# A change to a kernel

A Trainium2 kernel in raw Bass. Each change is traced through the code before it is run; then its result is given, and at the end why.

## The inputs

From the reference program:

~~~python
kernel_name = 'mk_decoder_postln_d1_seqx_r8_e54a5b'
~~~

The reference program's inputs, by name, type and shape:

~~~text
x: float32 [128, 64, 128]
ctx_1024: float32 [128, 64, 128]
L0_attn_W_in: float32 [512, 128]
L0_attn_conv_w: float32 [256, 4]
L0_attn_conv_b: float32 [256]
L0_attn_W_xp: float32 [40, 256]
L0_attn_W_dt: float32 [256, 8]
L0_attn_b_dt: float32 [256]
L0_attn_A_log: float32 [256, 16]
L0_attn_D: float32 [256]
L0_attn_W_out: float32 [128, 256]
L0_xattn_wq_w: float32 [128, 128]
L0_xattn_wq_b: float32 [128]
L0_xattn_wk_w: float32 [128, 128]
L0_xattn_wk_b: float32 [128]
L0_xattn_wv_w: float32 [128, 128]
L0_xattn_wv_b: float32 [128]
L0_xattn_wo_w: float32 [128, 128]
L0_xattn_wo_b: float32 [128]
L0_ffn_router_w: float32 [8, 128]
L0_ffn_fc1_w: float32 [8, 512, 128]
L0_ffn_fc1_b: float32 [8, 512]
L0_ffn_fc2_w: float32 [8, 128, 512]
L0_ffn_fc2_b: float32 [8, 128]
~~~

## The kernel

This version passes the check below. Parts that the changes do not touch are left out, as marked.

~~~python
from contextlib import ExitStack
import concourse.bass as bass
from concourse import mybir
BATCH, SEQ, D = 128, 64, 128
E_IN, NSTATE, NCONV, DTR = 256, 16, 4, 8
HEADS, DH = 16, 8
NEXP, HID = 8, 512
P = 128
TOK = 512
CHUNKS = BATCH * SEQ // TOK
NB = TOK // SEQ
NT = TOK // P
HALVES = E_IN // P
HB4 = HID // P
SLOTS = NSTATE
EPS = 1e-5
START = {"F": 0, "S": 1, "A": 2, "M": 3, "O": 4}
COLS = {}
_n = 0
for _name, _w in [("conv_w", HALVES * NCONV), ("conv_b", HALVES), ("b_dt", HALVES), ("skip_d", HALVES),
                  ("a_log", HALVES * NSTATE), ("bq", 1), ("bk", 1), ("bv", 1), ("b1", NEXP * HB4),
                  ("router", NEXP), ("group_mask", 4), ("head_mask", 4), ("half_mask", 2),
                  ("ident", P), ("w_dt_rows", E_IN), ("select", 32),
                  ("tie_order", NEXP), ("w_xp", HALVES * 104), ("w_in", 2 * E_IN), ("w_out", HALVES * D),
                  ("wq", D), ("wk", D), ("wv", D), ("wo", D)]:
# ... lines 26 to 32 left out
HIDDEN_SLOTS = {0: 0, 1: 4, 4: 8, 5: 12, 8: 16, 9: 20, 12: 24, 13: 28}
PROJECT_SLOTS = {2: 0, 3: 1, 6: 2, 7: 3, 10: 4, 11: 5, 14: 6, 15: 7}
UNITS = NSTATE * HALVES
ADDS = UNITS - HALVES
DECAY_RING, SCAN_RING = 8, 4
# ... lines 38 to 44 stand in the diff
NF = 5
def decoder_layer(nc, x_t, x_tok, ctx_t, params, w1, w2, out):
    F32, F32R, BF16 = mybir.dt.float32, mybir.dt.float32r, mybir.dt.bfloat16
    ALU, ACT, AX = mybir.AluOpType, mybir.ActivationFunctionType, mybir.AxisListType
    ctx = ExitStack()
    with ctx:
# ... lines 51 to 54 left out
        def sem(name):
            return ctx.enter_context(nc.semaphore(name))
# ... lines 57 to 60 left out
        select_bf = sb("select_bf", [96, 32], BF16)
# ... lines 62 to 66 left out
        xt = sb("xt", [P, 2, TOK])
        dt = sb("dt", [P, 2, HALVES, TOK])
        du = sb("du", [P, 2, HALVES, TOK])
        xc = sb("xc", [P, 2, HALVES, TOK])
        bc3 = sb("bc3", [96, 2, TOK], BF16)
        low = sb("low", [P, TOK])
        dt_low, comb_t = low[96:96 + DTR, :], low[0:NEXP, :]
        gz = sb("gz", [P, HALVES, TOK])
        decay = sb("decay", [P, DECAY_RING, TOK])
        state = sb("state", [P, SCAN_RING, TOK])
        c_all = sb("c_all", [P, 2, TOK])
        prod = sb("prod", [P, HALVES, TOK])
        ysum = sb("ysum", [P, 2, HALVES, TOK])
        xtok = sb("xtok", [P, NT, D])
        ctxs = sb("ctxs", [P, TOK])
        x1 = sb("x1", [P, NT, D])
        x1t = sb("x1t", [P, TOK])
# ... lines 84 to 88 left out
        att = sb("att", [P, NT, D])
        mx = sb("mx", [P, 2, 8])
        rden = sb("rden", [P, HEADS])
        x2 = sb("x2", [P, NT, D])
# ... lines 93 to 101 left out
        acc = sb("acc", [P, NT, D])
        obuf = att
        rl = sb("rl", [P, 4, NT, NEXP])
        rm = sb("rm", [P, 6, NT])
        comb = sb("comb", [P, NT, NEXP])
        ones_row = x2t[0:1, 0:P]
        def pc(name, a=0, b=None, rows=P, row0=0):
            lo, hi = COLS[name]
            return par[row0:row0 + rows, lo + a:(hi if b is None else lo + b)]
        ident = pc("ident")
        b_ps, c_ps, f_ps, y_ps = pb("b_ps"), pb("c_ps"), pb("f_ps"), pb("y_ps")
# ... lines 113 to 115 left out
        xt_in, ctx_in, xtok_in, stored = sem("xt_in"), sem("ctx_in"), sem("xtok_in"), sem("stored")
        setup = {n: sem("setup_" + n) for n in ("dve", "act", "pe", "pool")}
        xproj_done = sem("f_ps_filled")
        x_in_done = sem("x_in_copied")
        conv_done = sem("conv_step")
        silu_done = sem("silu_done")
        dtlow_done = sem("dt_low_copied")
        split_done = sem("bc_split_step")
        sp_parts = sem("softplus_parts")
        sp_exp = sem("softplus_exp")
        sp_ln = sem("softplus_ln")
        dt_done = sem("dt_done")
        du_done = sem("du_done")
        b_ready = sem("b_ready")
# ... lines 130 to 136 stand in the diff
        prod_done = sem("prod_done")
        add_done = sem("product_added")
        gate_step = sem("gate_step")
        a_filled = sem("a_ps_filled")
        k_done, v_done, x1t_done = sem("k_done"), sem("v_done"), sem("x1t_done")
# ... lines 142 to 148 left out
        att_done = sem("att_done")
        att_t_done = sem("att_t_done")
        ln_step = [sem(f"ln{i + 1}_step") for i in range(3)]
        ln_rstd = [sem(f"ln{i + 1}_rstd") for i in range(3)]
        ln_out = [sem(f"ln{i + 1}_out") for i in range(3)]
        x1_biased = sem("x1_biased")
# ... lines 155 to 158 left out
        y_filled = sem("y_ps_filled")
        route_step = sem("route_step")
        route_exp = sem("route_exp")
        combt_done = sem("comb_t_done")
        acc_done = sem("acc_done")
        def at(chunk, per, k):
            v = chunk * per + k
            return max(v, 0) if isinstance(v, int) else v
        acc_order = ["e0", "e1", "b2"] + [f"e{e}" for e in range(2, NEXP)]
        LN_STEPS = [NT + 8, NT + 8, NT + 7]
# ... lines 169 to 181 left out
        def a_reader(name):
            return A_READ[a_before(name)][0]
        def a_read(c, name):
            _, per, k = A_READ[a_before(name)]
            return at(c, per, k if A_ORDER.index(name) >= 2 else k - per)
        def a_count(c, name):
            return at(c, NA, A_ORDER.index(name) + 1)
        def a_bank(name):
            return a_ps[A_ORDER.index(name) % 2]
# ... lines 191 to 196 left out
        def y_count(c, name):
            return at(c, NY, Y_ORDER.index(name) + 1)
# ... lines 199 to 246 left out
        def _(pe):
# ... lines 248 to 253 left out
            def hidden(c, units):
                for u in units:
                    pe.wait_ge(gelu_done, at(c, HID_UNITS, u - 1))
                    w_hi, w_lo = w1_hi[:, u * P:(u + 1) * P], w1_lo[:, u * P:(u + 1) * P]
                    pe.matmul(h_ps[u % 2][:], w_hi, x2t_hi[:], start=True, stop=False)
                    pe.matmul(h_ps[u % 2][:], w_lo, x2t_hi[:], start=False, stop=False)
                    if u == 0:
                        pe.wait_ge(x2t_lo_done, at(c, 1, 1))
                    pe.matmul(h_ps[u % 2][:], w_hi, x2t_lo[:], start=False, stop=True).then_inc(h_ready, 1)
            def project(c, e):
                name = f"e{e}"
                pe.wait_ge(y_reader(name), y_read(c, name))
                pe.wait_ge(gelu_done, at(c, HID_UNITS, HB4 * (e + 1)))
                for t in range(NT):
                    for j in range(HB4):
                        u = HB4 * e + j
                        mm = pe.matmul(y_ps[:, t * P:(t + 1) * P], hid[:, u % HID_RING, t * P:(t + 1) * P],
                                       w2s[:, u * D:(u + 1) * D], start=j == 0, stop=j == HB4 - 1)
                mm.then_inc(y_filled, 1)
# ... lines 273 to 286 left out
            def probs_transposed(c, t):
                pe.wait_ge(exp_done, at(c, NT, t + 1))
                for u in range(2):
                    name = f"pt{t}{u}"
                    pe.wait_ge(a_reader(name), a_read(c, name))
                    for k in range(4):
                        hp = 4 * u + k
                        mm = pe.transpose(a_bank(name)[:, k * P:(k + 1) * P],
                                          probs[:, t % 2, hp * P:(hp + 1) * P], ident)
                    mm.then_inc(a_filled, 1)
            def values(c, t):
# ... lines 298 to 302 left out
                for hp in range(8):
                    for s in range(2):
                        mm = pe.matmul(f_ps[s * SEQ:(s + 1) * SEQ, hp * 18:(hp + 1) * 18],
# ... lines 306 to 308 left out
            def q_proj(c, half):
                name = f"q{half}"
                pe.wait_ge(a_reader(name), a_read(c, name))
                if half == 0:
                    pe.wait_ge(x1t_done, at(c, 1, 1))
                pe.matmul(a_bank(name)[:, 0:256], pc("wq"), x1t[:, half * 256:(half + 1) * 256],
                          start=True, stop=True).then_inc(a_filled, 1)
            def v_proj(c, v):
                name = f"v{v}"
                pe.wait_ge(a_reader(name), a_read(c, name))
                for k in range(4):
                    b = 4 * v + k
                    for r in range(2):
                        mm = pe.matmul(a_bank(name)[r * SEQ:(r + 1) * SEQ, k * P:(k + 1) * P],
                                       ctxs[:, b * SEQ:(b + 1) * SEQ], pc("wv"), start=True, stop=True)
                mm.then_inc(a_filled, 1)
            def dt_proj(F, h):
                if h == 0:
                    pe.wait_ge(split_done, at(F, 5, 2))
                    pe.wait_ge(dtlow_done, at(F, 1, 1))
                else:
# ... lines 330 to 350 stand in the diff
                            for h in range(HALVES):
                                if h == 0:
                                    pe.wait_ge(sp_parts, at(F, 4, 0))
                                    pe.wait_ge(att_done, at(F - 2, 4, 0))
                                else:
                                    pe.wait_ge(x_in_done, at(F, 2, 1))
                                pe.matmul(f_ps[:], pc("w_in", h * P, (h + 1) * P), xt[:, p, :],
# ... lines 358 to 371 stand in the diff
                            pe.wait_ge(a_reader("k"), a_read(A, "k"))
                            pe.matmul(a_bank("k")[:], pc("wk"), ctxs[:], start=True, stop=True)\
# ... lines 374 to 405 stand in the diff
                            for t in range(NT):
                                pe.wait_ge(ln_out[1], at(M, 4, t + 1))
                                mm = pe.transpose(y_ps[:, t * P:(t + 1) * P], x2[:, t, :], ident)
                            mm.then_inc(y_filled, 1)
                            pe.wait_ge(x2t_done, at(M, 1, 1))
                            pe.wait_ge(x2t_hi_done, at(M, 1, 1))
                            for t in range(NT):
                                mm = pe.matmul(y_ps[:, t * NEXP:(t + 1) * NEXP], x2t[:, t * P:(t + 1) * P],
                                               pc("router"), start=True, stop=True)
                            mm.then_inc(y_filled, 1)
                        if s == 5:
                            pe.wait_ge(y_reader("comb"), y_read(M, "comb"))
                            pe.wait_ge(route_step, at(M, 19, 19))
                            for t in range(NT):
                                mm = pe.transpose(y_ps[0:NEXP, t * P:(t + 1) * P], comb[:, t, :], ident)
                            mm.then_inc(y_filled, 1)
                        if s == 6:
                            pe.wait_ge(y_reader("b2"), y_read(M, "b2"))
                            pe.wait_ge(combt_done, at(M, 1, 1))
                            for t in range(NT):
# ... lines 426 to 435 stand in the diff
                            pe.wait_ge(gate_step, at(A, 4, 4))
                            for t in range(NT):
                                for h in range(HALVES):
                                    mm = pe.matmul(a_bank("out")[:, t * P:(t + 1) * P],
# ... lines 440 to 483 stand in the diff
        @block.scalar
        def _(act):
            act.wait_ge(par_in, 16)
            act.activation(neg_a[:], pc("a_log"), ACT.Exp).then_inc(setup["act"], 1)
            act.wait_ge(setup["pe"], 1)
            act.activation(bo[:], f_ps[:, 0:D], ACT.Copy).then_inc(setup["act"], 1)
# ... lines 490 to 492 left out
            def decays(S, p, n):
                for h in range(HALVES):
                    u = 2 * n + h
                    act.wait_ge(scan_done, at(S, UNITS, u - DECAY_RING + 1))
                    if u == 0:
                        act.wait_ge(dt_done, at(S, 2, 2))
                    act.activation(per_seq(decay[:, u % DECAY_RING, :])[:, :, 1:],
# ... lines 500 to 510 left out
            def q_parts(A, half):
                act.wait_ge(a_filled, a_count(A, f"q{half}"))
                for g in range(4):
                    act.activation(qm[:, g, :], a_bank(f"q{half}")[:, 0:256], ACT.Identity,
                                   scale=qscale[:, 2 * g:2 * g + 1], bias=qscale[:, 2 * g + 1:2 * g + 2])\
                        .then_inc(q_done, 1)
            def exp_probs(A, t):
                act.wait_ge(shift_done, at(A, 8, 2 * t + 2))
                act.activation(probs[:, t % 2, :], probs[:, t % 2, :], ACT.Exp).then_inc(exp_done, 1)
            def pt_copies(A, t):
                for u in range(2):
                    name = f"pt{t}{u}"
                    act.wait_ge(a_filled, a_count(A, name))
                    act.activation(probs_t[:, 4 * u:4 * u + 4, :], a_bank(name)[:].rearrange("p (k q) -> p k q", k=4),
                                   ACT.Copy).then_inc(pt_done, 1)
            def v_parts(A, v):
                act.wait_ge(a_filled, a_count(A, f"v{v}"))
                src = a_bank(f"v{v}")[:].rearrange("p (b k r d) -> p (b k) r d", b=4, k=8, r=2)
                dst = vv[:, 32 * v:32 * v + 32, :].rearrange("p k (r d) -> p k r d", r=2)
                for r in range(2):
                    act.activation(dst[:, :, r, 0:DH], src[:, :, r, :], ACT.Copy,
                                   scale=pc("half_mask", r, r + 1)).then_inc(v_done, 1)
            def softplus_parts(F, p, h):
                act.wait_ge(xproj_done, at(F, NF, 4 + h))
                if h == 0:
                    act.wait_ge(split_done, at(F, 5, 5))
                act.activation(dt[:, p, h, :], f_ps[:], ACT.Relu, bias=pc("b_dt", h, h + 1)).then_inc(sp_parts, 1)
                act.activation(du[:, p, h, :], f_ps[:], ACT.Abs, bias=pc("b_dt", h, h + 1)).then_inc(sp_parts, 1)
            def iteration(it, p):
                c = chunks_of(it)
                F, S, A, M = (c.get(x) for x in "FSAM")
                for s in range(SLOTS):
                    if S is not None:
                        act.wait_ge(c_ready, at(S, NSTATE, s + 1))
                        act.wait_ge(prod_done, at(S, UNITS, 2 * s - 2))
                        act.activation(c_all[:, s % 2, :], c_ps[:], ACT.Copy).then_inc(c_taken, 1)
                    if M is not None and s == 2:
                        act.wait_ge(route_step, at(M, 19, 13))
                        act.activation(rm[:, 3, :], rm[:, 2, :], ACT.Exp).then_inc(route_exp, 1)
# ... lines 550 to 574 stand in the diff
                        if s == 1:
                            act.wait_ge(a_filled, a_count(A, "k"))
                            for j in range(4):
                                act.activation(km[:, j, :], a_bank("k")[:], ACT.Identity,
                                               scale=pc("head_mask", j, j + 1), bias=kbias[:, j:j + 1])\
                                    .then_inc(k_done, 1)
                        if s == 3:
                            v_parts(A, 0)
                        if s == 4:
                            q_parts(A, 0)
                        if s == 5:
                            v_parts(A, 1)
# ... lines 587 to 602 stand in the diff
                            act.wait_ge(a_filled, a_count(A, "att"))
                            act.activation(x1t[:], a_bank("att")[:], ACT.Copy).then_inc(att_t_done, 1)
                    if F is not None:
                        if s == 5:
# ... lines 607 to 614 stand in the diff
                                act.activation(du[:, p, h, :], du[:, p, h, :], ACT.Exp, scale=-1.0)\
                                    .then_inc(sp_exp, 1)
                        if s == 11:
                            for h in range(HALVES):
                                act.wait_ge(sp_exp, at(F, 2, h + 1))
                                act.activation(du[:, p, h, :], du[:, p, h, :], ACT.Ln, bias=1.0).then_inc(sp_ln, 1)
# ... lines 621 to 631 stand in the diff
            dve.memset(decay[:], 0.0).then_inc(setup["dve"], 1)
            dve.memset(ones_row, 1.0).then_inc(setup["dve"], 1)
            dve.memset(vv[:], 0.0).then_inc(setup["dve"], 1)
            dve.wait_ge(par_in, 16)
            dve.tensor_copy(select_bf[:], pc("select", rows=96)).then_inc(setup["dve"], 1)
            dve.tensor_scalar(kbias[:], pc("head_mask"), pc("bk"), None, ALU.mult).then_inc(setup["dve"], 1)
            dve.wait_ge(setup["dve"], 3)
            for r in range(2):
                one = vv[:, :, r * (DH + 1) + DH]
                dve.tensor_scalar(one, one, pc("half_mask", r, r + 1), None,
                                  ALU.add).then_inc(setup["dve"], 1)
            qv = qscale[:].rearrange("p (g k) -> p g k", k=2)
            dve.tensor_scalar(qv[:, :, 0], pc("group_mask"), float(DH) ** -0.5, None, ALU.mult)\
                .then_inc(setup["dve"], 1)
            dve.tensor_scalar(qv[:, :, 1], pc("group_mask"), pc("bq"), float(DH) ** -0.5, ALU.mult, ALU.mult)\
# ... lines 647 to 654 left out
            def ln_stats(c, i, src, made, made_at):
# ... lines 656 to 671 left out
            def ln_scale(c, i, dst, src):
                dve.wait_ge(ln_rstd[i], at(c, 1, 1))
                for t in range(NT):
                    dve.tensor_scalar(dst[:, t, :], src[:, t, :], ln_mean[:, i, t:t + 1], ln_rs[:, i, t:t + 1],
                                      ALU.subtract, ALU.mult).then_inc(ln_out[i], 1)
# ... lines 677 to 700 left out
            def normalise(A, t):
                v = f_ps[:, 0:HEADS * (DH + 1)].rearrange("p (h d) -> p h d", h=HEADS)
                dve.wait_ge(pv_filled, at(A, 4, t + 1))
                dve.reciprocal(rden[:], v[:, :, DH]).then_inc(rden_done, 1)
                dve.wait_ge(rden_done, at(A, 4, t + 1))
                dve.tensor_tensor(att[:, t, :].rearrange("p (h d) -> p h d", h=HEADS), v[:, :, 0:DH],
                                  rden[:].unsqueeze(2).to_broadcast([P, HEADS, DH]), ALU.mult).then_inc(att_done, 1)
# ... lines 708 to 728 left out
            def weigh_experts(M):
                dve.wait_ge(route_exp, at(M, 1, 1))
                route(M, 14, dve.tensor_scalar, rm[:, 4, :], rm[:, 3, :], 1.0, None, ALU.add)
                route(M, 15, dve.reciprocal, rm[:, 4, :], rm[:, 4, :])
                route(M, 16, dve.tensor_tensor, rm[:, 5, :], rm[:, 3, :], rm[:, 4, :], ALU.mult)
                route(M, 17, dve.tensor_tensor, rl[:, 1], rl[:, 1], over_experts(4), ALU.mult)
                route(M, 18, dve.tensor_tensor, rl[:, 2], rl[:, 2], over_experts(5), ALU.mult)
                route(M, 19, dve.tensor_tensor, comb[:], rl[:, 1], rl[:, 2], ALU.add)
# ... lines 737 to 747 left out
            def split_bc(F, p):
# ... lines 749 to 754 left out
                dve.tensor_tensor(r1, f_ps[0:96, :], bc3[:, p, :], ALU.subtract).then_inc(split_done, 1)
                dve.wait_ge(split_done, at(F, 5, 2))
                dve.tensor_copy(bc3[32:64, p, :], r1[32:64]).then_inc(split_done, 1)
                dve.tensor_copy(t2[64:96], r1[64:96]).then_inc(split_done, 1)
                dve.wait_ge(split_done, at(F, 5, 4))
                dve.tensor_tensor(bc3[64:96, p, :], r1[64:96], t2[64:96], ALU.subtract).then_inc(split_done, 1)
            def iteration(it, p):
                c = chunks_of(it)
                F, S, A, M, O = (c.get(x) for x in "FSAMO")
                for s in range(SLOTS):
                    if S is not None:
                        for h in range(HALVES):
                            u = 2 * s + h
                            if h == 0:
                                if s == 0:
                                    dve.wait_ge(du_done, at(S, 2, 2))
                                dve.wait_ge(b_ready, at(S, NSTATE, s + 1))
# ... lines 772 to 806 stand in the diff
                            dve.tensor_copy(comb_t, y_ps[0:NEXP, :]).then_inc(combt_done, 1)
                        if s == 6:
                            dve.wait_ge(y_filled, y_count(M, "b2"))
                            dve.wait_ge(acc_done, at(M, 9, 2))
                            dve.tensor_tensor(acc[:], y_ps[:].rearrange("p (t d) -> p t d", t=NT), acc[:], ALU.add)\
                                .then_inc(acc_done, 1)
                    if S is not None:
                        for h in range(HALVES):
                            u = 2 * s + h
                            dve.wait_ge(decay_done, at(S, UNITS, u + 1))
                            dve.wait_ge(input_done, at(S, UNITS, u + 1))
# ... lines 818 to 823 stand in the diff
                            dve.wait_ge(add_done, at(A, ADDS, ADDS - 1 + h))
                            dve.scalar_tensor_tensor(y, xc[:, p, h, :], pc("skip_d", h, h + 1), y,
# ... lines 826 to 832 stand in the diff
                        if s == 1:
                            choose_experts(M)
                        if s == 2:
                            weigh_experts(M)
# ... lines 837 to 845 stand in the diff
                            conv_taps(F, p, [(0, 3), (1, 2)])
# ... lines 847 to 859 stand in the diff
                            dve.tensor_tensor(dt[:, p, h, :], dt[:, p, h, :], du[:, p, h, :], ALU.add)\
                                .then_inc(dt_done, 1)
                        for h in range(HALVES):
                            dve.wait_ge(dt_done, at(F, 2, h + 1))
                            dve.tensor_tensor(du[:, p, h, :], dt[:, p, h, :], xc[:, p, h, :], ALU.mult)\
# ... lines 865 to 867 left out
        def _(pool):
# ... lines 869 to 871 left out
            def rstd(c, i):
                pool.wait_ge(ln_step[i], at(c, LN_STEPS[i], LN_STEPS[i]))
                pool.tensor_tensor(ln_rs[:, i, :], ln_ve[:, i, :], half_pow[:], ALU.pow).then_inc(ln_rstd[i], 1)
            def iteration(it, p):
# ... lines 876 to 887 stand in the diff
                            if s == 0:
                                pool.wait_ge(gate_step, at(S - 1, 4, 0))
                            else:
                                pool.wait_ge(add_done, at(S, ADDS, u - 3))
                            if h == 0:
                                pool.wait_ge(c_taken, at(S, NSTATE, s + 1))
                            pool.wait_ge(scan_done, at(S, UNITS, u + 1))
# ... lines 895 to 900 stand in the diff
                                pool.wait_ge(prod_done, at(S, UNITS, 2 * s + h + 1))
                                pool.tensor_tensor(y, y, prod[:, h, :], ALU.add).then_inc(add_done, 1)
                    if M is not None and s == 0:
# ... lines 904 to 907 left out
                    if A is not None and s == 4:
                        pool.wait_ge(a_filled, a_count(A, "x1t"))
                        pool.tensor_tensor(x1[:], x1[:], bo[:].unsqueeze(1).to_broadcast([P, NT, D]),
                                           ALU.add).then_inc(x1_biased, 1)
            run(pool, iteration)
def kernel(**inputs):
# ... lines 914 to 920 left out
    def put(name, m, row0=0):
        lo = COLS[name][0]
# ... lines 923 to 969 left out
~~~

## The check

Each version is built for the chip and then run in the instruction-level simulator with its race detector on. The run must end, and the outputs must be finite and agree with the reference within bounds. A version can fail by a data race, a semaphore race, a deadlock, NaN or inf, wrong values, a read of memory that it has not written, or a refusal by the build. The simulator fills memory that was never written with NaN and refuses most reads of bytes that still belong to an earlier tile. The race detector takes semaphore waits and drains, with what follows from them, as order. Queue order serves between TensorE's matmuls and transposes, except in the row-tile case below; on another engine it does not order a compute instruction's write after an earlier compute instruction's read, whatever the distance. It also counts as data races, when nothing orders them, two engines on one PSUM bank and 32-partition quadrant, reads included; two matmuls from different row tiles of one tiling mode into one bank and quadrant; and two Pool instructions in which different Q7 cores both read or both write the same 16 partitions, the cores being counted from each operand's start partition. A wait on an engine's compute instruction covers its earlier compute instructions. Most reads of SBUF or PSUM bytes last written under another tensor's name are refused, padding included.

## Change 1, to the kernel above

~~~diff
--- before.py
+++ after.py
@@ -38,7 +38,7 @@
 HID_UNITS = NEXP * HB4
 HID_RING = 8
 A_ORDER = ["k", "out", "v0", "x1t", "q0", "v1", "sc00", "sc01", "sc10", "sc11", "q1", "pt00", "pt01",
-           "pt10", "pt11", "sc20", "sc21", "sc30", "sc31", "pt20", "pt21", "pt30", "pt31", "att", "o"]
+           "sc20", "sc21", "pt10", "pt11", "sc30", "sc31", "pt20", "pt21", "pt30", "pt31", "att", "o"]
 NA = len(A_ORDER)
 Y_ORDER = ["x2t", "router", "e0", "e1", "comb", "b2", "e2", "e3", "e4", "e5", "e6", "e7"]
 NY = len(Y_ORDER)
@@ -130,7 +130,7 @@
         c_ready = sem("c_ps_filled")
         c_taken = sem("c_ps_taken")
         z_filled = sem("z_filled")
-        z_done = sem("z_gate_done")
+        z_step = sem("z_step")
         decay_done = sem("decay_done")
         input_done = sem("scan_input_done")
         scan_done = sem("scan_done")
@@ -330,21 +330,19 @@
                     pe.wait_ge(sp_parts, at(F, 4, 2))
                 pe.matmul(f_ps[:], pc("w_dt_rows", h * P, (h + 1) * P, DTR, 96),
                           dt_low, start=True, stop=True).then_inc(xproj_done, 1)
+            def broadcast(S, q, n):
+                if n == 0:
+                    pe.wait_ge(split_done, at(S, 5, 5))
+                pe.wait_ge(input_done, at(S, UNITS, 2 * n))
+                pe.matmul(b_ps[:], select_bf[:, n:n + 1].to_broadcast([96, P]), bc3[:, q, :],
+                          start=True, stop=True).then_inc(b_ready, 1)
+                pe.wait_ge(c_taken, at(S, NSTATE, n))
+                pe.matmul(c_ps[:], select_bf[:, NSTATE + n:NSTATE + n + 1].to_broadcast([96, P]),
+                          bc3[:, q, :], start=True, stop=True).then_inc(c_ready, 1)
             def iteration(it, p):
                 c = chunks_of(it)
                 F, S, A, M = (c.get(x) for x in "FSAM")
                 for s in range(SLOTS):
-                    if S is not None:
-                        if s == 0:
-                            pe.wait_ge(split_done, at(S, 5, 5))
-                        pe.wait_ge(input_done, at(S, UNITS, 2 * s))
-                        pe.matmul(b_ps[:], select_bf[:, s:s + 1].to_broadcast([96, P]), bc3[:, 1 - p, :],
-                                  start=True, stop=True).then_inc(b_ready, 1)
-                        pe.wait_ge(c_taken, at(S, NSTATE, s))
-                        if s == 6:
-                            pe.wait_ge(z_done, at(S, 2, 2))
-                        pe.matmul(c_ps[:], select_bf[:, NSTATE + s:NSTATE + s + 1].to_broadcast([96, P]),
-                                  bc3[:, 1 - p, :], start=True, stop=True).then_inc(c_ready, 1)
                     if F is not None:
                         if s == 0:
                             pe.wait_ge(xt_in, at(F, 16, 16))
@@ -358,14 +356,12 @@
                                           start=True, stop=True).then_inc(xproj_done, 1)
                         if s == 6:
                             if S is not None:
-                                pe.wait_ge(z_done, at(S, 2, 1))
+                                pe.wait_ge(z_step, at(S, 3, 3))
                             for h in range(HALVES):
                                 pe.wait_ge(silu_done, at(F, 2, h + 1))
                                 mm = pe.matmul(f_ps[0:104, :], pc("w_xp", h * 104, (h + 1) * 104),
                                                xc[:, p, h, :], start=h == 0, stop=h == 1)
                             mm.then_inc(xproj_done, 1)
-                        if s == 8:
-                            dt_proj(F, 1)
                     if A is not None:
                         if s == 0:
                             pe.wait_ge(ctx_in, at(A, 16, 16))
@@ -374,32 +370,30 @@
                                 .then_inc(a_filled, 1)
                         if s == 2:
                             v_proj(A, 0)
-                        if s == 3:
-                            pe.wait_ge(a_reader("x1t"), a_read(A, "x1t"))
-                            for t in range(NT):
-                                pe.wait_ge(ln_out[0], at(A, 4, t + 1))
-                                mm = pe.transpose(a_bank("x1t")[:, t * P:(t + 1) * P], x1[:, t, :], ident)
-                            mm.then_inc(a_filled, 1)
-                        if s == 7:
-                            q_proj(A, 1)
-                            probs_transposed(A, 0)
-                        if s == 9:
-                            scores(A, 2)
-                        if s == 10:
-                            scores(A, 3)
+                        if s == 5:
+                            scores(A, 0)
+                        if s == 6:
+                            scores(A, 1)
                         if s == 11:
                             probs_transposed(A, 2)
                         if s == 12:
                             values(A, 2)
-                            probs_transposed(A, 3)
-                        if s == 13:
-                            values(A, 3)
-                        if s == 14:
-                            pe.wait_ge(a_reader("att"), a_read(A, "att"))
-                            pe.wait_ge(att_done, at(A, 4, 4))
+                        if s == 15:
+                            pe.wait_ge(a_reader("o"), a_read(A, "o"))
+                            pe.wait_ge(att_t_done, at(A, 1, 1))
                             for t in range(NT):
-                                mm = pe.transpose(a_bank("att")[:, t * P:(t + 1) * P], att[:, t, :], ident)
+                                mm = pe.matmul(a_bank("o")[:, t * P:(t + 1) * P], x1t[:, t * P:(t + 1) * P],
+                                               pc("wo"), start=True, stop=True)
                             mm.then_inc(a_filled, 1)
+                    if M is not None:
+                        if s in (1, 4, 8, 9, 12, 13):
+                            hidden(M, range(HIDDEN_SLOTS[s], HIDDEN_SLOTS[s] + 4))
+                        if s in (3, 7, 10, 14, 15):
+                            project(M, PROJECT_SLOTS[s])
+                    if S is not None and s < SLOTS - 1:
+                        broadcast(S, 1 - p, s + 1)
+                    if F is not None and s == SLOTS - 1:
+                        broadcast(F, p, 0)
                     if M is not None:
                         if s == 0:
                             pe.wait_ge(y_reader("x2t"), y_read(M, "x2t"))
@@ -426,10 +420,10 @@
                                 mm = pe.matmul(y_ps[:, t * P:(t + 1) * P], comb_t[:, t * P:(t + 1) * P],
                                                pc("b2_rows", rows=NEXP), start=True, stop=True)
                             mm.then_inc(y_filled, 1)
-                        if s in HIDDEN_SLOTS:
+                        if s in (0, 5):
                             hidden(M, range(HIDDEN_SLOTS[s], HIDDEN_SLOTS[s] + 4))
-                    if F is not None and s == 7:
-                        dt_proj(F, 0)
+                        if s in (2, 6, 11):
+                            project(M, PROJECT_SLOTS[s])
                     if A is not None:
                         if s == 1:
                             pe.wait_ge(a_reader("out"), a_read(A, "out"))
@@ -440,44 +434,54 @@
                                                    gz[:, h, t * P:(t + 1) * P],
                                                    pc("w_out", h * D, (h + 1) * D), start=h == 0, stop=h == 1)
                             mm.then_inc(a_filled, 1)
+                        if s == 3:
+                            pe.wait_ge(a_reader("x1t"), a_read(A, "x1t"))
+                            for t in range(NT):
+                                pe.wait_ge(ln_out[0], at(A, 4, t + 1))
+                                mm = pe.transpose(a_bank("x1t")[:, t * P:(t + 1) * P], x1[:, t, :], ident)
+                            mm.then_inc(a_filled, 1)
                         if s == 4:
                             q_proj(A, 0)
                             v_proj(A, 1)
-                        if s == 5:
-                            scores(A, 0)
-                        if s == 6:
-                            scores(A, 1)
+                        if s == 7:
+                            q_proj(A, 1)
+                            probs_transposed(A, 0)
                         if s == 8:
+                            scores(A, 2)
+                        if s == 9:
                             if F is not None:
                                 pe.wait_ge(sp_parts, at(F, 4, 4))
                             if F is None and S is not None:
-                                pe.wait_ge(z_done, at(S, 2, 1))
+                                pe.wait_ge(z_step, at(S, 3, 3))
                             if F is None and S is None:
                                 pe.wait_ge(att_done, at(A, 4, 0))
                             values(A, 0)
                             probs_transposed(A, 1)
-                        if s == 9:
+                        if s == 10:
                             values(A, 1)
-                    if S is not None and s == 4:
-                        if F is not None:
+                            scores(A, 3)
+                        if s == 12:
+                            probs_transposed(A, 3)
+                        if s == 13:
+                            values(A, 3)
+                        if s == 14:
+                            pe.wait_ge(a_reader("att"), a_read(A, "att"))
+                            pe.wait_ge(att_done, at(A, 4, 4))
+                            for t in range(NT):
+                                mm = pe.transpose(a_bank("att")[:, t * P:(t + 1) * P], att[:, t, :], ident)
+                            mm.then_inc(a_filled, 1)
+                    if S is not None and s in (2, 4):
+                        if s == 4:
+                            pe.wait_ge(z_step, at(S, 3, 1))
+                        if s == 2 and F is not None:
                             pe.wait_ge(x_in_done, at(F, 2, 2))
-                        else:
+                        if s == 2 and F is None:
                             pe.wait_ge(att_done, at(S - 1, 4, 0))
-                        pe.matmul(f_ps[:], pc("w_in", E_IN, E_IN + P), xt[:, 1 - p, :],
+                        lo = E_IN + (s // 2 - 1) * P
+                        pe.matmul(f_ps[:], pc("w_in", lo, lo + P), xt[:, 1 - p, :],
                                   start=True, stop=True).then_inc(z_filled, 1)
-                    if S is not None and s == 5:
-                        pe.wait_ge(c_taken, at(S, NSTATE, 6))
-                        pe.matmul(c_ps[:], pc("w_in", E_IN + P, E_IN + 2 * P), xt[:, 1 - p, :],
-                                  start=True, stop=True).then_inc(z_filled, 1)
-                    if M is not None and s in PROJECT_SLOTS:
-                        project(M, PROJECT_SLOTS[s])
-                    if A is not None and s == 14:
-                        pe.wait_ge(a_reader("o"), a_read(A, "o"))
-                        pe.wait_ge(att_t_done, at(A, 1, 1))
-                        for t in range(NT):
-                            mm = pe.matmul(a_bank("o")[:, t * P:(t + 1) * P], x1t[:, t * P:(t + 1) * P],
-                                           pc("wo"), start=True, stop=True)
-                        mm.then_inc(a_filled, 1)
+                    if F is not None and s in (7, 8):
+                        dt_proj(F, s - 7)
             pe.wait_ge(setup["dve"], SETUP_DVE)
             pe.wait_ge(w2_in, 16)
             run(pe, iteration)
@@ -550,25 +554,36 @@
                     if S is not None:
                         for n in DECAY_SLOTS.get(s, []):
                             decays(S, 1 - p, n)
-                    if F is not None and s == 0:
-                        for h in range(HALVES):
-                            act.wait_ge(xproj_done, at(F, NF, h + 1))
-                            if h == 0:
-                                act.wait_ge(input_done, at(F - 1, UNITS, 0))
-                            act.activation(du[:, p, h, :], f_ps[:], ACT.Copy).then_inc(x_in_done, 1)
-                    if F is not None and s == 6:
-                        act.wait_ge(xproj_done, at(F, NF, 3))
-                        act.activation(dt_low, f_ps[96:96 + DTR, :], ACT.Copy).then_inc(dtlow_done, 1)
-                    if F is not None and s == 8:
-                        softplus_parts(F, p, 1)
+                        if s == 3:
+                            act.wait_ge(z_filled, at(S, 2, 1))
+                            act.wait_ge(a_filled, a_count(S - 1, "out"))
+                            act.activation(gz[:, 0, :], f_ps[:], ACT.Copy).then_inc(z_step, 1)
+                    if F is not None:
+                        if s == 0:
+                            for h in range(HALVES):
+                                act.wait_ge(xproj_done, at(F, NF, h + 1))
+                                if h == 0:
+                                    act.wait_ge(input_done, at(F - 1, UNITS, 0))
+                                act.activation(du[:, p, h, :], f_ps[:], ACT.Copy).then_inc(x_in_done, 1)
+                        if s == 6:
+                            act.wait_ge(xproj_done, at(F, NF, 3))
+                            act.activation(dt_low, f_ps[96:96 + DTR, :], ACT.Copy).then_inc(dtlow_done, 1)
+                        if s in (8, 9):
+                            softplus_parts(F, p, s - 8)
                     if M is not None and s == 0:
                         act.wait_ge(y_filled, y_count(M, "x2t"))
                         act.wait_ge(h_ready, at(M, HID_UNITS, 0))
                         act.activation(x2t_hi[:], y_ps[:], ACT.Copy).then_inc(x2t_hi_done, 1)
                         act.activation(x2t[:], y_ps[:], ACT.Copy).then_inc(x2t_done, 1)
-                    if A is not None and s == 4:
-                        act.wait_ge(a_filled, a_count(A, "x1t"))
-                        act.activation(x1t[:], a_bank("x1t")[:], ACT.Copy).then_inc(x1t_done, 1)
+                    if A is not None:
+                        if s == 4:
+                            act.wait_ge(a_filled, a_count(A, "x1t"))
+                            act.activation(x1t[:], a_bank("x1t")[:], ACT.Copy).then_inc(x1t_done, 1)
+                        if s == 8:
+                            q_parts(A, 1)
+                            pt_copies(A, 0)
+                        if s == 10:
+                            pt_copies(A, 1)
                     if M is not None and s in HIDDEN_SLOTS:
                         gelus(M, range(HIDDEN_SLOTS[s], HIDDEN_SLOTS[s] + 4))
                     if A is not None:
@@ -587,16 +602,12 @@
                         if s == 6:
                             exp_probs(A, 0)
                         if s == 7:
-                            q_parts(A, 1)
-                            pt_copies(A, 0)
                             exp_probs(A, 1)
-                        if s == 8:
-                            pt_copies(A, 1)
                         if s == 10:
                             exp_probs(A, 2)
                         if s == 11:
+                            pt_copies(A, 2)
                             exp_probs(A, 3)
-                            pt_copies(A, 2)
                         if s == 12:
                             pt_copies(A, 3)
                         if s == 14:
@@ -607,8 +618,6 @@
                             for h in range(HALVES):
                                 act.wait_ge(conv_done, at(F, 8, 7 + h))
                                 act.activation(xc[:, p, h, :], xc[:, p, h, :], ACT.Silu).then_inc(silu_done, 1)
-                        if s == 7:
-                            softplus_parts(F, p, 0)
                         if s == 10:
                             for h in range(HALVES):
                                 act.wait_ge(sp_parts, at(F, 4, 2 * h + 2))
@@ -621,11 +630,10 @@
                         for n in FIRST_DECAYS.get(s, []):
                             decays(F, p, n)
                     if S is not None and s == 5:
-                        for h in range(HALVES):
-                            act.wait_ge(z_filled, at(S, 2, h + 1))
-                            if h == 0:
-                                act.wait_ge(a_filled, a_count(S - 1, "out"))
-                            act.activation(gz[:, h, :], (c_ps if h else f_ps)[:], ACT.Silu).then_inc(z_done, 1)
+                        act.wait_ge(z_step, at(S, 3, 1))
+                        act.activation(gz[:, 0, :], gz[:, 0, :], ACT.Silu).then_inc(z_step, 1)
+                        act.wait_ge(z_filled, at(S, 2, 2))
+                        act.activation(gz[:, 1, :], f_ps[:], ACT.Silu).then_inc(z_step, 1)
             run(act, iteration)
         @block.vector
         def _(dve):
@@ -772,35 +780,29 @@
                             dve.wait_ge(prod_done, at(S, UNITS, u - SCAN_RING + 1))
                             dve.tensor_tensor(state[:, u % SCAN_RING, :], b_ps[:], du[:, 1 - p, h, :], ALU.mult)\
                                 .then_inc(input_done, 1)
-                    if O is not None and s == 0:
-                        combine(O, NEXP - 1)
+                    if O is not None:
+                        if s == 0:
+                            combine(O, NEXP - 1)
+                        if s == 3:
+                            dve.wait_ge(stored, at(O, 16, 0))
+                            ln_scale(O, 2, obuf, acc)
+                    if M is not None and s and s - 1 in PROJECT_SLOTS:
+                        combine(M, PROJECT_SLOTS[s - 1])
                     if M is not None and s == 0:
                         ln_scale(M, 1, x2, x2)
                     if A is not None:
-                        if s == 2:
-                            dve.wait_ge(a_filled, a_count(A, "out"))
-                            dve.wait_ge(xtok_in, at(A, 16, 16))
-                            dve.tensor_tensor(x1[:], a_bank("out")[:].rearrange("p (t d) -> p t d", t=NT), xtok[:],
-                                              ALU.add).then_inc(ln_step[0], 1)
-                            ln_stats(A, 0, x1, ln_step[0], at(A, LN_STEPS[0], 1))
                         if s == 3:
                             ln_scale(A, 0, x1, x1)
-                        if s == 9:
+                        if s in (7, 9, 11):
+                            shift(A, (s - 5) // 2)
+                        if s == 10:
                             if O is not None:
                                 dve.wait_ge(stored, at(O, 16, 16))
                             normalise(A, 0)
-                        if s == 10:
+                        if s == 11:
                             normalise(A, 1)
-                        if s == 12:
-                            normalise(A, 2)
-                        if s == 15:
-                            dve.wait_ge(a_filled, a_count(A, "o"))
-                            dve.wait_ge(x1_biased, at(A, 1, 1))
-                            dve.tensor_tensor(x2[:], a_bank("o")[:].rearrange("p (t d) -> p t d", t=NT), x1[:],
-                                              ALU.add).then_inc(ln_step[1], 1)
-                            ln_stats(A, 1, x2, ln_step[1], at(A, LN_STEPS[1], 1))
-                    if F is not None and s == 7:
-                        split_bc(F, p)
+                        if s == 14:
+                            normalise(A, 3)
                     if M is not None:
                         if s == 5:
                             dve.wait_ge(y_filled, y_count(M, "comb"))
@@ -818,6 +820,8 @@
                             dve.tensor_tensor_scan(state[:, u % SCAN_RING, :], decay[:, u % DECAY_RING, :],
                                                    state[:, u % SCAN_RING, :], 0.0, ALU.mult, ALU.add)\
                                 .then_inc(scan_done, 1)
+                    if F is not None and s == 7:
+                        split_bc(F, p)
                     if A is not None and s == 0:
                         for h in range(HALVES):
                             y = ysum[:, p, h, :]
@@ -826,7 +830,7 @@
                                                      ALU.mult, ALU.add).then_inc(gate_step, 1)
                         for h in range(HALVES):
                             dve.wait_ge(gate_step, at(A, 4, h + 1))
-                            dve.wait_ge(z_done, at(A, 2, h + 1))
+                            dve.wait_ge(z_step, at(A, 3, h + 2))
                             dve.tensor_tensor(gz[:, h, :], ysum[:, p, h, :], gz[:, h, :], ALU.mult)\
                                 .then_inc(gate_step, 1)
                     if M is not None:
@@ -837,9 +841,6 @@
                     if O is not None:
                         if s == 1:
                             ln_stats(O, 2, acc, acc_done, at(O, 9, 9))
-                        if s == 3:
-                            dve.wait_ge(stored, at(O, 16, 0))
-                            ln_scale(O, 2, obuf, acc)
                     if F is not None:
                         if s == 4:
                             dve.wait_ge(gate_step, at(F - 2, 4, 4))
@@ -847,13 +848,22 @@
                         if s == 5:
                             conv_taps(F, p, [(2, 1), (3, 0)])
                     if A is not None:
-                        for t, slot in enumerate((6, 7, 9, 10)):
-                            if s == slot:
-                                shift(A, t)
-                        if s == 13:
-                            normalise(A, 3)
-                    if M is not None and s - 1 in PROJECT_SLOTS:
-                        combine(M, PROJECT_SLOTS[s - 1])
+                        if s == 2:
+                            dve.wait_ge(a_filled, a_count(A, "out"))
+                            dve.wait_ge(xtok_in, at(A, 16, 16))
+                            dve.tensor_tensor(x1[:], a_bank("out")[:].rearrange("p (t d) -> p t d", t=NT), xtok[:],
+                                              ALU.add).then_inc(ln_step[0], 1)
+                            ln_stats(A, 0, x1, ln_step[0], at(A, LN_STEPS[0], 1))
+                        if s == 6:
+                            shift(A, 0)
+                        if s == 12:
+                            normalise(A, 2)
+                        if s == 15:
+                            dve.wait_ge(a_filled, a_count(A, "o"))
+                            dve.wait_ge(x1_biased, at(A, 1, 1))
+                            dve.tensor_tensor(x2[:], a_bank("o")[:].rearrange("p (t d) -> p t d", t=NT), x1[:],
+                                              ALU.add).then_inc(ln_step[1], 1)
+                            ln_stats(A, 1, x2, ln_step[1], at(A, LN_STEPS[1], 1))
                     if F is not None and s == 12:
                         for h in range(HALVES):
                             dve.wait_ge(sp_ln, at(F, 2, h + 1))
@@ -876,12 +886,6 @@
                 c = chunks_of(it)
                 S, A, M, O = (c.get(x) for x in "SAMO")
                 for s in range(SLOTS):
-                    if O is not None and s == 2:
-                        rstd(O, 2)
-                    if A is not None and s == 2:
-                        rstd(A, 0)
-                    if A is not None and s == 15:
-                        rstd(A, 1)
                     if S is not None:
                         for h in range(HALVES):
                             u = 2 * s + h
@@ -895,6 +899,13 @@
                             pool.tensor_tensor(prod[:, h, :] if s else ysum[:, 1 - p, h, :],
                                                state[:, u % SCAN_RING, :], c_all[:, s % 2, :], ALU.mult)\
                                 .then_inc(prod_done, 1)
+                    if O is not None and s == 2:
+                        rstd(O, 2)
+                    if A is not None and s == 2:
+                        rstd(A, 0)
+                    if A is not None and s == 15:
+                        rstd(A, 1)
+                    if S is not None:
                         for h in range(HALVES):
                             y = ysum[:, 1 - p, h, :]
                             if s:
~~~

### Trace

1. The diff in order, without judgement.
   - `A_ORDER`: sc20/sc21 move before pt10/pt11, with 25 names still. This touches both a_ps banks.
   - `z_done` becomes `z_step`, with 3 increments per chunk.
   - PE: `broadcast` is issued one slot ahead (b_ps, c_ps, bc3). `dt_proj` moves to the end of slots 7 and 8. The A work is split into an early and a late block. `hidden` and `project` are split into an early group and a middle group. z goes through f_ps in slots 2 and 4.
   - ACT: z copy in slot 3, Silu in slot 5. `softplus_parts` moves to slots 8 and 9. `q_parts(A, 1)` and the pt copies move.
   - DVE: `combine`, `shift`, `normalise`, `ln_scale(O...)`, `split_bc` and the first LN statistics move. The gate waits on `z_step`.
   - Pool: `rstd` moves behind the products.

2. Does the PE issue order still match `A_ORDER`? By slot, PE issues: k; out; v0; x1t; q0, v1; sc0x; sc1x; q1, pt0x; sc2x; pt1x; sc3x; pt2x; pt3x; att; o. The new list has the same order, so `a_count` agrees with the fills. Indices: q0 = 4, v1 = 5, sc00 = 6, sc01 = 7. Banks are index % 2.

3. z path.
   - PE slot 2 has `lo = E_IN`, and slot 4 has `E_IN + P`.
   - ACT slot 3 waits for `z_filled` 2S+1 and for `out` of chunk S-1, then copies to `gz[:, 0, :]` (`z_step` 3S+1).
   - PE slot 4 waits for that before it refills f_ps.
   - ACT slot 5 waits for 3S+1, applies Silu in place (3S+2), waits for `z_filled` 2S+2, and writes gz half 1 (3S+3).
   - The gate waits for `at(A, 3, h + 2)`, which is 2 and 3. The x-projection and `values(A, 0)` wait for 3.
   - The old gz readers on PE are covered by the `out` wait. This place closes.

4. Broadcast one slot ahead. In slot s, n = s+1. `input_done` 2(s+1) comes from the DVE inputs at the head of slot s, and `c_taken` s+1 from the head of ACT slot s. For n = 0 the call is `broadcast(F, p, 0)` in slot 15, and p there is 1-p when that chunk becomes S. Its waits are the chunk's own `split_done` (all 5), and the previous chunk's full 32 inputs and 16 C copies. DVE slot s+1 then finds `b_ready` s+2 already issued by PE slot s. No cycle here by itself.

5. Probs ring. `shift(A, 2)` writes slot 0 of probs after sc20, which PE issues behind pt00/pt01. The Trainium skill's TensorE page says matmuls start and complete in program order, so a fill of sc20 covers those reads. sc30 is likewise behind pt1x. The `probs_t` copies wait for a pt fill that follows the previous `values`. Safe.

6. Pool slot 2: products need `scan_done` of DVE slot 2; `rstd(A, 0)` needs the statistics at the end of DVE slot 2. DVE slot 3 needs `prod_done` up to 2s-1+... resolved by numbers: u = 6 and 7 wait for 3 and 4 products, which are Pool slot 1. No loop.

7. y_ps order: e0 in slot 2, e1 in 3, comb in 5, b2 then e2 in 6, e3 in 7. `combine(e0)` is in DVE slot 3, early, and PE's e1 waits for it. DVE reaches it with `b_ready` 4 from PE slot 2. This closes.

8. Slot 4 across PE and ACT. PE: early `hidden(M, 8..11)`, broadcast, then `q_proj(A, 0)` and `v_proj(A, 1)`. ACT: x1t copy (filled in PE slot 3), `gelus(8..11)`, `q_parts(A, 0)`. Hidden precedes the q and v fills on PE, and gelus precedes `q_parts` on ACT. Consistent.

9. Slot 5 with A and M both present (first at iteration 3, where M = 0 and A = 1).
   - PE now issues `scores(A, 0)` in the early A block. `hidden(M, range(12, 16))` comes later, under `if s in (0, 5):` behind broadcast and comb.
   - ACT, in printed order: `if M is not None and s in HIDDEN_SLOTS: gelus(...)` with HIDDEN_SLOTS[5] = 12, and only afterwards `if s == 5: v_parts(A, 1)`.

   Does scores need `v_parts(A, 1)`? sc01 is index 7, bank 1. The name before it in bank 1 is v1, index 5, whose readers are the two ACT copies of `v_parts(A, 1)` that raise `v_done`. The body of `scores` is left out, but every printed user of `a_bank` on PE first runs `pe.wait_ge(a_reader(name), a_read(c, name))`, and overwriting v1 before it is read would itself be wrong.

10. Can ACT get past gelus without PE's later hidden? Unit 12's h_ps fill is the `h_ready` increment in `hidden`, and a Gelu of unit 12 has to follow it. The `gelus` body is left out; `h_ready` is the fill semaphore that it has to consume. PE issues unit 12 only after sc01. So PE holds at sc01 for `v_done`, ACT holds at gelus for `h_ready`, and each is behind the other in its own queue.

    Is there an escape? The TensorE page allows only LDWEIGHTS to be pulled ahead; matmuls stay in order, and a wait in the PE stream holds everything behind it. ACT is strict FIFO. v_parts has no other printed site. The cycle stands.

    The removed text shows the former order: hidden under `if s in HIDDEN_SLOTS:` came before the A block with `scores(A, 0)`, so v_parts was reachable.

11. Remaining slots, for a similar inversion.
    - Slot 8: ACT waits for dt_proj 0, q1 and pt0x, all of PE slot 7, ahead of gelus(16..19); PE's hidden is early. Good.
    - Slot 9: `softplus_parts` half 1 needs PE slot 8. Good.
    - Slots 12 and 13: hidden follows `values(A, 2)`, whose copies are ACT slot 11. Good.
    - Slot 1: hidden is early. Good.

12. Weighing. The slot 5 circle is fixed by issue order, not timing, and occurs on every run once A and M overlap, with 16 chunks. No earlier fault was found in iterations 0 to 2. The only reservation is the unseen bodies of `scores` and `gelus`; a missing wait there would give a bank race instead. The forecast is a deadlock between PE and ACT in slot 5.

Verdict before the run: it deadlocks (chance of passing: 4 in 100).

### Result

The version deadlocked.

~~~text
DeadlockException: Deadlock detected!
simulate(): machine quiescent with 13 timeline(s) still parked — deadlock:
  Core 0: ACT waits for PE, PE waits for ACT.
  The program has branches, so an instruction said to be still to come may never run.
  Core 0: ACT is stuck at I-4581 (EventSemaphore, just before kernel.py:541): f_ps_filled (Sem111) is 13 and must be >= 14. PE I-434 (Matmult, kernel.py:331) would add 1, but comes 5 instructions after I-428, where PE is stuck; 16 more instructions would add to it.
  Core 0: PE is stuck at I-428 (Matmult, kernel.py:294): q_done (Sem137) is 4 and must be >= 8. ACT I-4585 (Activation, kernel.py:518) would add 1, but comes 3 instructions after I-4581, where ACT is stuck; 43 more instructions would add to it.
  Core 0: DVE is stuck at I-6942 (EventSemaphore, just before kernel.py:781): b_ready (Sem122) is 25 and must be >= 26. PE I-436 (Matmult, kernel.py:337) would add 1, but comes 6 instructions after I-428, where PE is stuck; 70 more instructions would add to it.
  Core 0: PL is stuck at I-10097 (EventSemaphore, just before kernel.py:899): c_ps_taken (Sem124) is 25 and must be >= 26. ACT I-4595 (Activation, kernel.py:550) would add 1, but comes 10 instructions a
~~~

## Trying a fix

ACT's count 14 is 5·2 + 4: `softplus_parts(F, p, 0)` for F = 2, slot 8, iteration 2. PE's count 8 is q_done of A = 0 after `q_parts(A, 1)`. In slot 7 PE issues q1, pt00, then pt01, whose bank was q1's; `dt_proj(F, 0)`, 14's producer, stands behind it. The diff put `q_parts(A, 1)` behind softplus in ACT slot 8. The message is cut after PL's ACT I-4595. The repair must read q1 before softplus waits; moving softplus keeps the new slots. Iteration 3 likely repeats the slip: in slot 5 sc01 precedes hidden while `v_parts(A, 1)` follows gelus; in slot 6 sc10 precedes b2 while `shift(A, 0)`, sc00's reader, follows the b2 add. Scores go to the late block.

~~~diff
--- before.py
+++ after.py
@@ -371,8 +371,4 @@
                         if s == 2:
                             v_proj(A, 0)
-                        if s == 5:
-                            scores(A, 0)
-                        if s == 6:
-                            scores(A, 1)
                         if s == 11:
                             probs_transposed(A, 2)
@@ -444,4 +440,8 @@
                             q_proj(A, 0)
                             v_proj(A, 1)
+                        if s == 5:
+                            scores(A, 0)
+                        if s == 6:
+                            scores(A, 1)
                         if s == 7:
                             q_proj(A, 1)
@@ -569,6 +569,4 @@
                             act.wait_ge(xproj_done, at(F, NF, 3))
                             act.activation(dt_low, f_ps[96:96 + DTR, :], ACT.Copy).then_inc(dtlow_done, 1)
-                        if s in (8, 9):
-                            softplus_parts(F, p, s - 8)
                     if M is not None and s == 0:
                         act.wait_ge(y_filled, y_count(M, "x2t"))
@@ -585,4 +583,6 @@
                         if s == 10:
                             pt_copies(A, 1)
+                    if F is not None and s in (8, 9):
+                        softplus_parts(F, p, s - 8)
                     if M is not None and s in HIDDEN_SLOTS:
                         gelus(M, range(HIDDEN_SLOTS[s], HIDDEN_SLOTS[s] + 4))
~~~

ACT slot 8 now reads q1 and the pt0 fills before it waits for `dt_proj(F, 0)`, so PE can reach that projection. In slots 5 and 6 hidden and b2 precede the scores, so both readers become reachable. The fill order still matches `A_ORDER`, and no count changes. Traced by slot, the other printed waits close. The bodies of `scores`, `shift` and `gelus` are left out, so a hidden race or wait remains the risk; a pass is likely. Chance of passing: 85 in 100.

The patched version passed the check.

The run confirms that the version ends and passes with all hunks together; the patched version was not run on a chip. Moving `softplus_parts` cures the reported circle, though it now waits behind `q_parts` and `pt_copies`. The scores move gives up their early place; it rests partly on left-out bodies and was not tested alone. `v_parts(A, 1)` before `gelus` and `shift(A, 0)` in DVE's early block are other places to mend. Nor must the repair read q1 before softplus waits, as the text before the patch says: `dt_proj(F, 0)` ahead of `probs_transposed(A, 0)` on PE would also break the reported circle.

## Why change 1 failed

The rule comes from code and message: a wait cannot be met by an increment queued behind another wait whose own increment is queued behind the first. The kernel before the change also had `dt_proj(F, 0)` behind the transposes, but ACT ran `q_parts(A, 1)` before `softplus_parts(F, p, 0)` in slot 7. A chip would hang too: the Trainium skill's hang page names unsatisfiable waits, and its TensorE page gives ACT strict FIFO and ordered matmuls.

The trace in hindsight. Right outcome, wrong cause. Step 10 decided it with a slot 5 circle that needs M, first present in iteration 3; the run stopped in iteration 2.

Step 11 is false: "all of PE slot 7, ahead of gelus(16..19) ... Good". ACT's wait for `dt_proj(F, 0)` stands ahead of the `q_parts(A, 1)` on which pt01, in that same PE slot, depends. Step 12 is false: "No earlier fault was found in iterations 0 to 2" missed this, and "deadlock between PE and ACT in slot 5" should be PE slot 7 against ACT slot 8.

The slot 5 circle is likely real but no run reached it; it rested on the left-out bodies of `scores` and `gelus`. Step 11 also passed over slot 6, where sc10 likely waits for a `shift(A, 0)` behind the b2 add. The patched version has neither order, since its scores follow hidden and b2 on PE.

To carry over. When fills and their readers move between slots on two in-order queues, expand each helper into its per-bank waits and check every wait inside the slot, since pt01's wait on q1's reader sat between two PE calls of the same slot.
